# A change to a kernel

A Trainium2 kernel in raw Bass. Each change is traced through the code before it is run; then its result is given, and at the end why.

## The inputs

From the reference program:

~~~python
kernel_name = 'mk_hybrid_d1_jaxref_r4_0a09bd'
~~~

The reference program's inputs, by name, type and shape:

~~~text
L0_attn_a_sequence: float32 [1, 4096, 256]
L0_attn_a_A: float32 [256, 16]
L0_attn_a_W_B: float32 [16, 256]
L0_attn_a_b_B: float32 [16]
L0_attn_a_W_C: float32 [16, 256]
L0_attn_a_b_C: float32 [16]
L0_attn_a_W_Delta: float32 [1, 256]
L0_attn_a_b_Delta: float32 [1]
L0_attn_a_bias_Delta: float32 [1]
L0_attn_b_Wq: float32 [256, 256]
L0_attn_b_bq: float32 [256]
L0_attn_b_Wk: float32 [256, 256]
L0_attn_b_bk: float32 [256]
L0_attn_b_Wv: float32 [256, 256]
L0_attn_b_bv: float32 [256]
L0_attn_b_Wo: float32 [256, 256]
L0_attn_b_bo: float32 [256]
L0_ffn_theta: float32 [256, 256]
L0_ffn_phi: float32 [256, 256]
L0_ffn_theta_noise: float32 [256, 256]
L0_ffn_phi_noise: float32 [256, 256]
~~~

## The kernel

This version passes the check below. Parts that the changes do not touch are left out, as marked.

~~~python
from contextlib import ExitStack
import numpy as np
import concourse.bass as bass
from concourse import mybir
F32 = mybir.dt.float32
BF16 = mybir.dt.bfloat16
ACT = mybir.ActivationFunctionType
ALU = mybir.AluOpType
AXX = mybir.AxisListType.X
P = 128
S = 4096
D = 256
DH = D // P
NT = S // P
TPC = 4
CH = TPC * P
NC = S // CH
NS = 16
CPT = P // NS
NJ = D // CPT
NJH = NJ // DH
SC = 1024
NSC = S // SC
TPS = SC // P
H = 16
DK = D // H
EPS = 1e-5
NPART = 3
Q_SLOTS = (0, 0, 0, 1, 1, 2)
K_SLOTS = (0, 1, 2, 0, 1, 0)
KR = DK * len(Q_SLOTS)
KM = KR + NPART
SCALE = 0.25
# ... lines 34 to 40 stand in the diff
MROW_STEP = 60
TWO_PI = 2 * np.pi
C1, C2 = 6.28125, float(np.float32(TWO_PI - 6.28125))
C3 = TWO_PI - C1 - C2
ROUND = 1.5 * 2 ** 23
PI_IN = 3.1415925
class Chain:
    def __init__(self, eng, done, base=0):
        self.eng, self.done, self.base, self.n = eng, done, base, 0
    def link(self, ins):
        ins.then_inc(self.done, 1)
        self.n += 1
        self.eng.wait_ge(self.done, self.base + self.n)
class Mem:
    pass
def make_sems(nc, ctx, stage, names):
    return [ctx.enter_context(nc.semaphore(f"{stage}_{n}")) for n in names.split()]
def looped(eng, n, body):
    with eng.Fori(0, n - 1) as i:
        body(i, True)
    body(n - 1, False)
def wait_apart(eng, sem, value, passed):
    eng.wait_ge(sem, value)
    eng.sem_inc(passed, 1)
def layer_stats(nc, mem, tile):
    return nc.vector.bn_stats(mem.six[:, tile, :], mem.x[:, tile, :])
def aggregate_stats(nc, mem, done):
    for t in range(NT):
        last = nc.vector.bn_aggr(mem.mv[:, t, :], mem.six[:, t, :])
    last.then_inc(done, 1)
def norm_tiles(nc, mem, chunk, done):
    for k in range(TPC):
        t = chunk * TPC + k
        last = nc.vector.tensor_scalar(mem.xn[:, k, :], mem.x[:, t, :], mem.mv[:, t, 0:1],
                                       mem.rstd[:, t, 0:1], ALU.subtract, ALU.mult)
    last.then_inc(done, 1)
def transpose_chunk(nc, out, src, ident):
    for h in range(DH):
        for k in range(TPC):
            last = nc.tensor.transpose(out[:, h, k * P:(k + 1) * P], src[:, k, h * P:(h + 1) * P], ident[:])
    return last
def norm_and_project(nc, mem, io):
    with ExitStack() as ctx:
        def sb(name, shape, dt):
            return ctx.enter_context(nc.sbuf_tensor(name, shape, dt))
        w_bcd = sb("w_bcd", [P, DH, 3, P], F32)
        bias = sb("bias_bcd", [P, 4], F32)
# ... lines 88 to 93 left out
        tp = ctx.enter_context(nc.psum_tensor("np_tp", [P, DH, CH], F32))
        pb = ctx.enter_context(nc.psum_tensor("np_proj", [P, 3, CH], F32))
        (loaded, consts, pool_step, dve_step, stats_done, std_ready, gather_done, xn_ready, t_ready, xnt_ready,
         hi_ready, rest_ready, mid_ready, lo_ready, proj_ready, proj_read, neg_ready, exp_ready, ln_ready) = make_sems(
# ... lines 98 to 100 left out
        with nc.Block() as block:
            @block.sync
            def _(sp):
                xv = io.x.rearrange("a (t p) d -> (a p) t d", p=P)
                for q in range(4):
                    sp.dma_start(mem.x[:, 8 * q:8 * q + 8, :], xv[:, 8 * q:8 * q + 8, :]).then_inc(x_loaded[q], 16)
                sp.dma_start(w_bcd[:], io.w_bcd.rearrange("(h p) j c -> p h j c", p=P)).then_inc(loaded, 16)
                sp.dma_start(bias[:], io.bias_bcd).then_inc(loaded, 16)
                sp.dma_start(mem.a_scale[:], io.a_tiles).then_inc(loaded, 16)
# ... lines 110 to 175 left out
            def _(act):
# ... lines 177 to 191 left out
                nc.scalar.activation(soft[:], soft[:], ACT.Ln, bias=1.0).then_inc(ln_ready, 1)
            @block.tensor
            def _(pe):
                pe.wait_ge(consts, 1)
                pe.wait_ge(loaded, 48)
                pe.wait_ge(xn_ready, 1)
                transpose_chunk(nc, tp, mem.xn, mem.ident).then_inc(t_ready, 1)
                def chunk(i, more):
                    pe.wait_ge(xnt_ready, i + 1)
                    for n in range(3):
                        for h in range(DH):
                            last = nc.tensor.matmul(pb[:, n, :], w_bcd[:, h, n, :], xnt[:, h, :],
                                                    start=(h == 0), stop=(h == DH - 1))
                    last.then_inc(proj_ready, 1)
                    if more:
                        pe.wait_ge(xn_ready, i + 2)
                        pe.wait_ge(proj_read, i + 1)
                        transpose_chunk(nc, tp, mem.xn, mem.ident).then_inc(t_ready, 1)
                looped(pe, NC, chunk)
def selective_scan(nc, mem):
    with ExitStack() as ctx:
        def sb(name, shape, dt):
            return ctx.enter_context(nc.sbuf_tensor(name, shape, dt))
# ... lines 215 to 222 left out
        ty = ctx.enter_context(nc.psum_tensor("y_tokens", [P, TPS, P], F32))
        (xr_ready, w_done, decay_ready, u_done, scan_done, carry_saved, hc_done, y_done, y_copied, y_turned,
         x_added, act_passed, pool_passed) = make_sems(
# ... lines 226 to 231 left out
        with nc.Block() as block:
            @block.tensor
            def _(pe):
                def spread_x(c, j, n):
                    pe.wait_ge(w_done, n + 1)
                    for b in range(SC // CH):
                        for part in range(NPART):
                            last = nc.tensor.matmul(
                                xr[:, j % 2, b * CH:(b + 1) * CH], mem.spread[:, j % NJH, :],
                                mem.xp[:, part, j // NJH, bass.ds(c * SC + b * CH, CH)],
                                start=(part == 0), stop=(part == NPART - 1))
                    last.then_inc(xr_ready, 1)
                def turn_y(k):
                    pe.wait_ge(y_copied, k)
                    pe.wait_ge(x_added, k)
                    for t in range(TPS):
                        last = nc.tensor.transpose(ty[:, t, :], ysb[:, t * P:(t + 1) * P], mem.ident[:])
                    last.then_inc(y_turned, 1)
# ... lines 250 to 259 stand in the diff
                        g, r = jj // 4, jj % 4
                        for b in range(SC // CH):
                            last = nc.tensor.matmul(
                                yb[32 * g:32 * g + 32, b * CH:(b + 1) * CH], mem.gather[:, j, :],
                                hc[:, j % 2, b * CH:(b + 1) * CH], start=(r == 0), stop=(r == 3),
                                tile_position=(0, 32 * g))
                        last.then_inc(y_done, 1)
# ... lines 267 to 272 stand in the diff
            def _(act):
                act.sem_inc(scan_done, 2)
                act.sem_inc(y_turned, 1)
                def copy_y(k):
                    act.wait_ge(y_done, k * NJH + 2)
                    act.wait_ge(y_turned, k)
                    nc.scalar.activation(ysb[:], yb[:], ACT.Copy).then_inc(y_copied, 1)
                def chunk(c, first, last_chunk):
                    for j in range(NJ):
                        wait_apart(act, scan_done, c * NJ + j + 1, act_passed)
                        nc.scalar.activation(decay[:, j % 2, :], mem.delta[:, bass.ts(c, SC)], ACT.Exp,
                                             scale=mem.a_scale[:, j:j + 1]).then_inc(decay_ready, 1)
                        if j % NJH == 2 and not (first and j < NJH):
                            copy_y(c * DH + j // NJH)
# ... lines 287 to 289 left out
            def _(dve):
                dve.sem_inc(w_done, 2)
                dve.sem_inc(x_added, 1)
                def add_y(k, tile, half):
                    dve.wait_ge(y_turned, k + 1)
                    xs = mem.x[:, bass.ds(tile, TPS), half * P:(half + 1) * P]
                    nc.vector.tensor_tensor(xs, ty[:], xs, ALU.add).then_inc(x_added, 1)
                def chunk(c, first, last_chunk):
                    for j in range(NJ):
                        n, b = c * NJ + j, j % 2
                        dve.wait_ge(xr_ready, n + 1)
                        nc.vector.tensor_tensor(w[:, b, :], xr[:, b, :], mem.b_rep[:, bass.ts(c, SC)],
                                                ALU.mult).then_inc(w_done, 1)
                        dve.wait_ge(w_done, n + 3)
                        dve.wait_ge(decay_ready, n + 1)
                        nc.vector.scalar_tensor_tensor(u[:, b, :], decay[:, b, :], -1.0, w[:, b, :], ALU.add,
                                                       ALU.mult).then_inc(u_done, 1)
                        dve.wait_ge(u_done, n + 1)
                        dve.wait_ge(hc_done, n + 1)
                        dve.wait_ge(carry_saved, n + NJ - 1)
                        nc.vector.tensor_tensor_scan(st[:, b, :], decay[:, b, :], u[:, b, :], mem.carry[:, j:j + 1],
                                                     ALU.mult, ALU.add).then_inc(scan_done, 1)
# ... lines 312 to 319 left out
            def _(pool):
                pool.sem_inc(carry_saved, NJ)
                pool.sem_inc(hc_done, 2)
                pool.sem_inc(y_done, 2)
                def chunk(c, first, last_chunk):
                    for j in range(NJ):
                        n, b = c * NJ + j, j % 2
                        wait_apart(pool, scan_done, n + 3, pool_passed)
                        nc.gpsimd.tensor_copy(mem.carry[:, j:j + 1], st[:, b, SC - 1:SC]).then_inc(carry_saved, 1)
                        wait_apart(pool, y_done, n + 1, pool_passed)
                        nc.gpsimd.tensor_tensor(hc[:, b, :], st[:, b, :], mem.c_rep[:, bass.ts(c, SC)],
                                                ALU.mult).then_inc(hc_done, 1)
                chunks(pool, chunk)
def ffn_weights(nc, mem, io):
    with ExitStack() as ctx:
        def sb(name, shape, dt):
            return ctx.enter_context(nc.sbuf_tensor(name, shape, dt))
# ... lines 337 to 339 left out
        loaded, step, ready = make_sems(nc, ctx, "fw", "loaded step ready")
        with nc.Block() as block:
            @block.sync
            def _(sp):
                for n, (w, e) in enumerate(((io.theta, io.theta_noise), (io.phi, io.phi_noise))):
                    sp.dma_start(ang[:, :, n, :], w.rearrange("(h p) o -> p h o", p=P)).then_inc(loaded, 16)
                    sp.dma_start(noise[:, :, n, :], e.rearrange("(h p) o -> p h o", p=P)).then_inc(loaded, 16)
# ... lines 347 to 360 left out
            def _(act):
                act.wait_ge(ready, 1)
                nc.scalar.activation(mem.w_ffn[:], ang[:].rearrange("p h a o -> p h (a o)"), ACT.Sin)
def ffn(nc, mem, stage, out=None):
    with ExitStack() as ctx:
        xnt = ctx.enter_context(nc.sbuf_tensor(f"{stage}_xnt", [P, DH, CH], F32))
# ... lines 367 to 369 left out
        tp = ctx.enter_context(nc.psum_tensor(f"{stage}_tp", [P, DH, CH], F32))
        ri = ctx.enter_context(nc.psum_tensor(f"{stage}_ri", [P, TPC, 2, D], F32))
# ... lines 372 to 383 left out
                def chunk(i, more):
                    act.wait_ge(ri_ready, i + 1)
                    act.wait_ge(amp_ready, i + 1)
                    nc.scalar.activation(sq[:], ri[:], ACT.Square).then_inc(sq_ready, 1)
                    if more:
                        act.wait_ge(t_ready, i + 2)
                        nc.scalar.activation(xnt[:], tp[:], ACT.Copy).then_inc(xnt_ready, 1)
                    act.wait_ge(sum_ready, i + 1)
                    act.wait_ge(x_ready, i + 1)
                    nc.scalar.activation(amp[:], sq[:, :, 0, :], ACT.Sqrt).then_inc(amp_ready, 1)
# ... lines 394 to 420 left out
                def chunk(i, more):
                    pe.wait_ge(xnt_ready, i + 1)
                    if more:
                        pe.wait_ge(xn_ready, i + 2)
                    for k in range(TPC):
                        for h in range(DH):
                            last = nc.tensor.matmul(ri[:, k, :, :], xnt[:, h, k * P:(k + 1) * P], mem.w_ffn[:, h, :],
                                                    start=(h == 0), stop=(h == DH - 1))
                    last.then_inc(ri_ready, 1)
                    if more:
                        transpose_chunk(nc, tp, mem.xn, mem.ident).then_inc(t_ready, 1)
# ... lines 432 to 434 left out
                def _(sp):
                    ov = out.rearrange("a (t p) d -> (a p) t d", p=P)
                    with sp.Fori(0, NC) as i:
                        sp.wait_ge(x_ready, i + 2)
                        sp.dma_start(ov[:, bass.ts(i, TPC), :], mem.x[:, bass.ts(i, TPC), :]).then_inc(stored, 16)
                    sp.wait_ge(stored, 16 * NC)
def attention_project(nc, mem, io):
    with ExitStack() as ctx:
        def sb(name, shape, dt):
            return ctx.enter_context(nc.sbuf_tensor(name, shape, dt))
# ... lines 445 to 455 left out
        tp = ctx.enter_context(nc.psum_tensor("ap_tp", [P, DH, CH], F32))
        vb = ctx.enter_context(nc.psum_tensor("ap_v", [P, TPC, D], F32))
        qb = ctx.enter_context(nc.psum_tensor("ap_qk", [P, 2, 2, CH], F32))
# ... lines 459 to 461 left out
        stored = (stored0, stored1)
        NU = 2 * DH
        with nc.Block() as block:
# ... lines 465 to 499 left out
            def _(pool):
                with pool.Fori(0, NC) as i:
                    for n in range(NU):
                        g, b = i * NU + n, n % 2
                        pool.wait_ge(terms, g + 3)
                        nc.gpsimd.tensor_tensor(roped[:, b], term[:, b, 0], term[:, b, 1], ALU.add).then_inc(roped_ready, 1)
                        pool.wait_ge(hi_ready, g + 1)
                        nc.gpsimd.tensor_tensor(rest[:, b], roped[:, b], parts[:, b, 0],
                                                ALU.subtract).then_inc(rest_ready, 1)
            @block.vector
            def _(dve):
# ... lines 511 to 516 left out
                dve.wait_ge(loaded, 112)
# ... lines 518 to 521 left out
                def chunk(i, more):
                    if more:
                        dve.wait_ge(t_ready, i + 1)
                        norm_tiles(nc, mem, i + 1, xn_ready)
                    dve.wait_ge(v_ready, i + 1)
                    for k in range(TPC):
                        last = nc.vector.tensor_tensor(mem.v[:, i * TPC + k, :], vb[:, k, :], b_v[:], ALU.add)
                    last.then_inc(v_read, 1)
                    for n in range(NU):
# ... lines 531 to 534 left out
                        for r in range(2):
                            last = nc.vector.scalar_tensor_tensor(
                                term[:, b, r], qb[:, b, r], b_qk[:, a, r, h:h + 1], trig[:, r, bass.ts(i, CH)],
                                ALU.add, ALU.mult)
                        last.then_inc(terms, 1)
# ... lines 540 to 544 left out
            def _(pe):
                pe.wait_ge(xn_ready, 1)
                transpose_chunk(nc, tp, mem.xn, mem.ident).then_inc(t_ready, 1)
                pe.wait_ge(loaded, 112)
                def chunk(i, more):
                    pe.wait_ge(xnt_ready, i + 1)
                    pe.wait_ge(v_read, i + 1)
                    for k in range(TPC):
                        for h in range(DH):
                            last = nc.tensor.matmul(vb[:, k, :], xnt[:, h, k * P:(k + 1) * P], w_v[:, h, :],
                                                    start=(h == 0), stop=(h == DH - 1))
                    last.then_inc(v_ready, 1)
                    for n in range(NU):
                        a, half, b = n // DH, n % DH, n % 2
                        pe.wait_ge(terms, i * NU + n + 1)
                        for r in range(2):
                            for h in range(DH):
                                last = nc.tensor.matmul(qb[:, b, r, :], w_qk[:, a, r, h, half * P:(half + 1) * P],
                                                        xnt[:, h, :], start=(h == 0), stop=(h == DH - 1))
                        last.then_inc(qk_ready, 1)
                    if more:
                        pe.wait_ge(xn_ready, i + 2)
                        transpose_chunk(nc, tp, mem.xn, mem.ident).then_inc(t_ready, 1)
                looped(pe, NC, chunk)
def attention(nc, mem):
    with ExitStack() as ctx:
        def sb(name, shape, dt):
            return ctx.enter_context(nc.sbuf_tensor(name, shape, dt))
        q_rows = sb("q_rows", [P, 2, S], BF16)
# ... lines 574 to 607 stand in the diff
                body(2 * pair + 1, 1, False, False)
                body(2 * pair + 2, 0, False, False)
            body(H - 1, 1, False, True)
        with nc.Block() as block:
            @block.sync
            def _(sp):
                def load(rows, which, slots, h, par, cols, sem):
# ... lines 615 to 653 stand in the diff
                pool.wait_ge(ones_set, 1)
                nc.gpsimd.memset(k_rows[KR:P, :, :], 1.0).then_inc(ones_set, 1)
                pool.wait_ge(ones_set, 2)
                def copy_v(h, par):
                    nc.gpsimd.tensor_copy(v_ones[:, par, :, 0:DK], mem.v[:, :, bass.ds(h * DK, DK)]).then_inc(v_ready, 1)
                copy_v(0, 0)
                copy_v(1, 1)
                with pool.Fori(0, (H - 2) // 2) as pair:
# ... lines 662 to 761 stand in the diff
                        if t == NKT:
                            copy_block(h, 0)
                heads(act, head)
# ... lines 765 to 776 stand in the diff
                    steps.link(nc.vector.tensor_tensor(neg_rest[:], neg_max[:], neg_parts[:, 0, :], ALU.subtract))
# ... lines 778 to 867 stand in the diff
    with ExitStack() as ctx:
        def sb(name, shape, dt, where=ctx):
            return where.enter_context(nc.sbuf_tensor(name, shape, dt))
        mem = Mem()
        mem.x = sb("x_res", [P, NT, D], F32)
        mem.xn = sb("xn", [P, TPC, D], F32)
        mem.six = sb("bn_six", [P, NT, 6], F32)
        mem.mv = sb("mean_var", [P, NT, 2], F32)
        mem.rstd = sb("rstd", [P, NT, 1], F32)
        mem.ident = sb("ident", [P, P], F32)
        mem.ident_b = sb("ident_b", [P, P], BF16)
        mem.eps = sb("eps", [P, 1], F32)
        mem.w_ffn = sb("w_ffn", [P, DH, 2 * D], F32)
        with ExitStack() as scan:
            mem.xp = sb("x_parts", [P, NPART, DH, S], BF16, scan)
            mem.b_rep = sb("b_rep", [P, S], F32, scan)
            mem.c_rep = sb("c_rep", [P, S], F32, scan)
            mem.delta = sb("delta", [P, S], F32, scan)
            mem.a_scale = sb("a_scale", [P, NJ], F32, scan)
            mem.spread = sb("spread", [P, NJH, P], BF16, scan)
            mem.gather = sb("gather", [P, NJ, 32], F32, scan)
            mem.carry = sb("carry", [P, NJ], F32, scan)
            norm_and_project(nc, mem, io)
            selective_scan(nc, mem)
# ... lines 892 to 901 stand in the diff
    freq = (1.0 / np.float32(10000.0) ** (np.arange(0, DK, 2, dtype=np.float32) / np.float32(DK))).astype(np.float32)
    ang = (np.arange(S, dtype=np.float32)[None, :] * freq[:, None]).astype(np.float32)
    cos, sin = np.cos(ang), np.sin(ang)
    return np.stack([np.tile(np.concatenate([cos, cos]), (P // DK, 1)),
                     np.tile(np.concatenate([-sin, sin]), (P // DK, 1))]).astype(np.float32)
def kernel(**inputs):
    import concourse.bacc as bacc
    from concourse.bass_utils import run_bass_kernel_spmd
    a = {n.removeprefix("L0_"): np.asarray(v) for n, v in inputs.items()}
    heads = lambda w: w.reshape(*w.shape[:-1], H, 2, DK // 2)
    swap = lambda w: heads(w)[..., ::-1, :].reshape(w.shape)
    by_state = lambda w: np.tile(w.T, (1, CPT))
    arrays = {
# ... lines 915 to 926 left out
        "w_o": a["attn_b_Wo"], "b_o": np.tile(a["attn_b_bo"], (P, 1)),
# ... lines 928 to 930 left out
    io = Mem()
    arrays = {f"in_{name}": np.ascontiguousarray(value) for name, value in arrays.items()}
    for name, value in arrays.items():
        io.__dict__[name.removeprefix("in_")] = nc.dram_tensor(name, value.shape, F32, kind="ExternalInput").ap()
# ... lines 935 to 938 left out
~~~

## The check

Each version is built for the chip and then run in the instruction-level simulator with its race detector on. The run must end, and the outputs must be finite and agree with the reference within bounds. A version can fail by a data race, a semaphore race, a deadlock, NaN or inf, wrong values, a read of memory that it has not written, or a refusal by the build. The simulator fills memory that was never written with NaN and refuses most reads of bytes that still belong to an earlier tile.

## Change 1, to the kernel above

~~~diff
--- before.py
+++ after.py
@@ -34,7 +34,7 @@
 QH = S // 2
 NKT = S // P
 STEPS = 2 * NKT
-GW = 1024
+SB = 3
 VW = 32
 MAXU = NT * NC
 MAX_STEPS = 58
@@ -250,10 +250,10 @@
                 def chunk(c, first, last_chunk):
                     for j in range(NJ):
                         n, k, jj = c * NJ + j, c * DH + j // NJH, j % NJH
-                        if j < NJ - 1:
-                            spread_x(c, j + 1, n + 1)
+                        if j < NJ - 2:
+                            spread_x(c, j + 2, n + 2)
                         elif not last_chunk:
-                            spread_x(c + 1, 0, n + 1)
+                            spread_x(c + 1, j + 2 - NJ, n + 2)
                         pe.wait_ge(hc_done, n + 3)
                         if jj == 0 and not (first and j == 0):
                             pe.wait_ge(y_copied, k)
@@ -267,6 +267,7 @@
                         if jj == 2 and not (first and j < NJH):
                             turn_y(k)
                 spread_x(0, 0, 0)
+                spread_x(0, 1, 1)
                 chunks(pe, chunk)
                 turn_y(NSC * DH)
             @block.scalar
@@ -574,34 +575,28 @@
         k_rows = sb("k_rows", [P, 2, S], BF16)
         v_ones = sb("v_ones", [P, 2, NKT, VW], F32)
         prob = sb("prob", [P, 2, QH], F32)
-        acc_sb = sb("acc_sb", [P, CH], F32)
-        rec = sb("recip_sum", [P, 4, 4, 1], F32)
+        acc_sb = sb("acc_sb", [P, 2, CH], F32)
         part_max = sb("part_max", [P, NT, NC], F32)
         neg_max = sb("neg_max", [P, NT], F32)
         neg_rest = sb("neg_rest", [P, NT], F32)
         neg_parts = sb("neg_parts", [P, NPART, NT], BF16)
         max_rows = sb("max_rows", [NPART * NT, P], BF16)
-        sb_ = ctx.enter_context(nc.psum_tensor("scores", [P, 2, GW], F32))
+        sc = ctx.enter_context(nc.psum_tensor("scores", [P, SB, CH], F32))
         acc = ctx.enter_context(nc.psum_tensor("acc", [P, CH], F32))
-        mx = ctx.enter_context(nc.psum_tensor("max_scores", [P, 2, CH], F32))
-        aux = ctx.enter_context(nc.psum_tensor("aux", [P, CH], F32))
-        (q_lo, k_lo, k_hi, q_hi, ones_set, v_ready, max_ready, max_read, neg_ready, aux_full, aux_read, rows_moved,
-         s_ready, exp_done, pv_done, acc_read, split_step, rec_step) = make_sems(
-            nc, ctx, "at", "qlo klo khi qhi ones v maxready maxread neg auxfull auxread rows s exp pv accread split rec")
+        mx = ctx.enter_context(nc.psum_tensor("max_scores", [P, 2, 2, CH], F32))
+        (q_lo, k_lo, k_hi, q_hi, ones_set, v_ready, max_ready, max_read, neg_ready, max_turned, max_copied, rows_moved,
+         s_ready, exp_done, pv_done, acc_read, split_step, stored0, stored1) = make_sems(
+            nc, ctx, "at", "qlo klo khi qhi ones v maxready maxread neg maxturned maxcopied rows s exp pv accread "
+            "split stored0 stored1")
+        stored = (stored0, stored1)
         PIECE = 16 * len(Q_SLOTS)
         LO, HI = slice(0, QH), slice(QH, S)
+        turned = mx[:, 0, 0, :].bitcast(BF16)[0:NPART * NT, 0:P]
         units = ([(t, c) for t in range(NT // 2) for c in range(NC // 2)]
                  + [(t, c) for t in range(NT // 2) for c in range(NC // 2, NC)]
                  + [(t, c) for t in range(NT // 2, NT) for c in range(NC)])
-        def units_of(step):
-            lo, hi = (min(MAXU, MAXU * s // MAX_STEPS) for s in (step, step + 1))
-            return range(lo, hi)
-        def block_use(h, half):
-            if isinstance(h, int) and h == H - 1 and half == 1:
-                return 3 * h + 2
-            return 3 * h + 1 if half == 0 else 3 * h + 3
-        def max_use(h):
-            return 3 * h - 1 if not (isinstance(h, int) and h == 0) else 0
+        def units_until(step, quarter):
+            return min(MAXU, MAXU * (4 * step + quarter) // (4 * MAX_STEPS))
         def heads(eng, body):
             body(0, 0, True, False)
             with eng.Fori(0, (H - 2) // 2) as pair:
@@ -615,39 +610,52 @@
                     for n, part in enumerate(slots):
                         sp.dma_start(rows[n * DK:(n + 1) * DK, par, cols],
                                      mem.qk_parts[which, part, bass.ds(h * DK, DK), cols]).then_inc(sem, 16)
-                def load_lo(h, par):
-                    load(q_rows, 0, Q_SLOTS, h, par, LO, q_lo)
-                    if not isinstance(h, int) or h >= 2:
-                        sp.wait_ge(s_ready, (h - 2) * (2 * STEPS) + 2 * (STEPS * 3 // 4))
-                    load(k_rows, 1, K_SLOTS, h, par, LO, k_lo)
-                def load_hi(h, par):
-                    load(k_rows, 1, K_SLOTS, h, par, HI, k_hi)
-                    load(q_rows, 0, Q_SLOTS, h, par, HI, q_hi)
+                def store(h, half):
+                    sp.wait_ge(acc_read, 2 * h + half + 1)
+                    for j in range(4):
+                        sp.dma_start(mem.att_t[bass.ds(h * DK, DK), half * QH + j * CH:half * QH + (j + 1) * CH],
+                                     acc_sb[32 * j:32 * j + DK, half, :]).then_inc(stored[half], 16)
+                    sp.dma_start(mem.sums[bass.ds(h * NC + half * 4, 4), :],
+                                 acc_sb[DK:DK + 97:32, half, :]).then_inc(stored[half], 16)
                 def move_max(h, par):
-                    sp.wait_ge(aux_read, max_use(h) + 1)
+                    sp.wait_ge(max_copied, h + 1)
                     for n in range(NPART):
                         sp.dma_start(q_rows[KR + n:KR + n + 1, par, :].rearrange("o (t q) -> o t q", q=P),
                                      max_rows[n * NT:(n + 1) * NT, :]).then_inc(rows_moved, 16)
-                def head(h, par, loads=True):
+                def head(h, par, first=False, loads=True):
+                    if not first:
+                        store(h - 1, 1)
                     if loads:
-                        sp.wait_ge(s_ready, h * (2 * STEPS) + STEPS)
-                        load_lo(h + 2, par)
+                        sp.wait_ge(s_ready, h * (4 * STEPS) + 2 * STEPS)
+                        load(q_rows, 0, Q_SLOTS, h + 2, par, LO, q_lo)
+                    store(h, 0)
+                    if loads:
+                        sp.wait_ge(s_ready, h * (4 * STEPS) + 3 * STEPS)
+                        load(k_rows, 1, K_SLOTS, h + 2, par, LO, k_lo)
                     move_max(h + 1, 1 - par)
                     if loads:
-                        sp.wait_ge(s_ready, h * (2 * STEPS) + 2 * STEPS)
-                        load_hi(h + 2, par)
-                load_lo(0, 0)
-                load_hi(0, 0)
-                sp.wait_ge(max_ready, MAXU // 2 + 1)
-                load_lo(1, 1)
-                load_hi(1, 1)
+                        sp.wait_ge(s_ready, h * (4 * STEPS) + 4 * STEPS)
+                        load(k_rows, 1, K_SLOTS, h + 2, par, HI, k_hi)
+                        load(q_rows, 0, Q_SLOTS, h + 2, par, HI, q_hi)
+                for h in range(2):
+                    load(q_rows, 0, Q_SLOTS, h, h, LO, q_lo)
+                    load(k_rows, 1, K_SLOTS, h, h, LO, k_lo)
+                    load(k_rows, 1, K_SLOTS, h, h, HI, k_hi)
+                    load(q_rows, 0, Q_SLOTS, h, h, HI, q_hi)
+                    if h == 0:
+                        sp.wait_ge(max_ready, MAXU // 4 + 1)
                 move_max(0, 0)
-                head(0, 0)
+                head(0, 0, first=True)
                 with sp.Fori(0, (H - 4) // 2) as pair:
                     head(2 * pair + 1, 1)
                     head(2 * pair + 2, 0)
                 head(H - 3, 1)
                 head(H - 2, 0, loads=False)
+                store(H - 2, 1)
+                store(H - 1, 0)
+                store(H - 1, 1)
+                for s in stored:
+                    sp.wait_ge(s, 16 * 5 * H)
             @block.gpsimd
             def _(pool):
                 nc.gpsimd.memset(v_ones[:], 1.0).then_inc(ones_set, 1)
@@ -662,100 +670,87 @@
                     for par in range(2):
                         pool.wait_ge(pv_done, (2 * pair + par + 1) * STEPS)
                         copy_v(2 * pair + 2 + par, par)
-            def max_unit_pe(pe, h, par, n):
-                t, c = units[n]
-                if n == 0:
-                    pe.wait_ge(q_lo, (h + 1) * PIECE)
-                    pe.wait_ge(k_lo, (h + 1) * PIECE)
-                if (t, c) == (0, NC // 2):
-                    pe.wait_ge(k_hi, (h + 1) * PIECE)
-                if (t, c) == (NT // 2, 0):
-                    pe.wait_ge(q_hi, (h + 1) * PIECE)
-                u = h * MAXU + n
-                if not isinstance(u, int) or u >= 2:
-                    pe.wait_ge(max_read, u - 1)
-                nc.tensor.matmul(mx[:, n % 2, :], q_rows[0:KR, par, t * P:(t + 1) * P],
-                                 k_rows[0:KR, par, c * CH:(c + 1) * CH], start=True, stop=True).then_inc(max_ready, 1)
-            def turn_max_pe(pe, h):
-                use = max_use(h)
-                pe.wait_ge(neg_ready, h + 1)
-                if not isinstance(use, int) or use > 0:
-                    pe.wait_ge(aux_read, use)
-                nc.tensor.transpose(aux[:].bitcast(BF16)[0:NPART * NT, 0:P], neg_parts[:].rearrange("p s t -> p (s t)"),
-                                    mem.ident_b[:]).then_inc(aux_full, 1)
             @block.tensor
             def _(pe):
-                def scores(h, par, t, group):
-                    half, kt = t // NKT, t % NKT
-                    if t == 0 and group == 0:
+                def max_unit(h, par, n):
+                    t, c = units[n]
+                    if n == 0:
+                        pe.wait_ge(q_lo, (h + 1) * PIECE)
+                        pe.wait_ge(k_lo, (h + 1) * PIECE)
+                        if not isinstance(h, int) or h > 0:
+                            pe.wait_ge(max_copied, h)
+                    if (t, c) == (0, NC // 2):
+                        pe.wait_ge(k_hi, (h + 1) * PIECE)
+                    if (t, c) == (NT // 2, 0):
+                        pe.wait_ge(q_hi, (h + 1) * PIECE)
+                    pair = h * (MAXU // 2) + n // 2
+                    if n % 2 == 0 and (not isinstance(pair, int) or pair >= 2):
+                        pe.wait_ge(max_read, pair - 1)
+                    mm = nc.tensor.matmul(mx[:, n // 2 % 2, n % 2, :], q_rows[0:KR, par, t * P:(t + 1) * P],
+                                          k_rows[0:KR, par, c * CH:(c + 1) * CH], start=True, stop=True)
+                    if n % 2:
+                        mm.then_inc(max_ready, 1)
+                def turn_max(h):
+                    pe.wait_ge(neg_ready, h + 1)
+                    nc.tensor.transpose(turned, neg_parts[:].rearrange("p s t -> p (s t)"),
+                                        mem.ident_b[:]).then_inc(max_turned, 1)
+                def scores(h, par, t, j):
+                    half, kt, n = t // NKT, t % NKT, 4 * t + j
+                    if n == 0:
                         pe.wait_ge(rows_moved, (h + 1) * 16 * NPART)
-                    g = h * (2 * STEPS) + 2 * t + group
-                    if not isinstance(g, int) or g >= 2:
-                        pe.wait_ge(exp_done, g - 1)
-                    for b in range(GW // CH):
-                        q0 = half * QH + group * GW + b * CH
-                        last = nc.tensor.matmul(sb_[:, group, b * CH:(b + 1) * CH],
-                                                k_rows[0:KM, par, kt * P:(kt + 1) * P],
-                                                q_rows[0:KM, par, q0:q0 + CH], start=True, stop=True)
-                    last.then_inc(s_ready, 1)
-                def turn_block(h, half):
-                    pe.wait_ge(acc_read, 2 * h + half + 1)
-                    pe.wait_ge(aux_read, block_use(h, half))
-                    for i in range(4):
-                        last = nc.tensor.transpose(aux[:, i * P:(i + 1) * P], acc_sb[:, i * P:(i + 1) * P], mem.ident[:])
-                    last.then_inc(aux_full, 1)
+                    ago = 1 if n == 0 else SB
+                    done = h * (4 * STEPS) + n + 1 - ago
+                    if not isinstance(done, int) or done > 0:
+                        pe.wait_ge(exp_done, done)
+                    q0 = half * QH + j * CH
+                    nc.tensor.matmul(sc[:, n % SB, :], k_rows[0:KM, par, kt * P:(kt + 1) * P],
+                                     q_rows[0:KM, par, q0:q0 + CH], start=True, stop=True).then_inc(s_ready, 1)
                 def head(h, par, first, last_head):
                     for t in range(STEPS):
                         half, kt = t // NKT, t % NKT
-                        todo = [] if last_head else list(units_of(t))
-                        for group in range(2):
+                        for j in range(4):
+                            if j == 3:
+                                if t == 0:
+                                    pe.wait_ge(v_ready, h + 1)
+                                if kt == 0 and not (first and t == 0):
+                                    pe.wait_ge(acc_read, 2 * h + half)
+                                pe.wait_ge(exp_done, h * (4 * STEPS) + 4 * t + 4)
+                                for i in range(4):
+                                    last = nc.tensor.matmul(acc[32 * i:32 * i + VW, :], v_ones[:, par, kt, :],
+                                                            prob[:, t % 2, i * CH:(i + 1) * CH], start=(kt == 0),
+                                                            stop=(kt == NKT - 1), tile_position=(0, 32 * i))
+                                last.then_inc(pv_done, 1)
                             if t < STEPS - 1:
-                                scores(h, par, t + 1, group)
+                                scores(h, par, t + 1, j)
                             elif not last_head:
-                                scores(h + 1, 1 - par, 0, group)
-                            part = todo[:(len(todo) + 1) // 2] if group == 0 else todo[(len(todo) + 1) // 2:]
-                            for n in part:
-                                max_unit_pe(pe, h + 1, 1 - par, n)
-                        if t == 0:
-                            pe.wait_ge(v_ready, h + 1)
-                        if kt == 0 and not (first and t == 0):
-                            pe.wait_ge(acc_read, 2 * h + half)
-                        pe.wait_ge(exp_done, h * (2 * STEPS) + 2 * t + 2)
-                        for j in range(4):
-                            last = nc.tensor.matmul(acc[32 * j:32 * j + VW, :], v_ones[:, par, kt, :],
-                                                    prob[:, t % 2, j * CH:(j + 1) * CH], start=(kt == 0),
-                                                    stop=(kt == NKT - 1), tile_position=(0, 32 * j))
-                        last.then_inc(pv_done, 1)
-                        if t == 2 and not first:
-                            turn_block(h - 1, 1)
-                        if t == NKT + 2:
-                            turn_block(h, 0)
+                                scores(h + 1, 1 - par, 0, j)
+                            if not last_head:
+                                for n in range(units_until(t, j), units_until(t, j + 1)):
+                                    max_unit(h + 1, 1 - par, n)
                         if t == MROW_STEP and not last_head:
-                            turn_max_pe(pe, h + 1)
+                            turn_max(h + 1)
                 pe.wait_ge(ones_set, 2)
                 for n in range(MAXU):
-                    max_unit_pe(pe, 0, 0, n)
-                turn_max_pe(pe, 0)
-                for group in range(2):
-                    scores(0, 0, 0, group)
+                    max_unit(0, 0, n)
+                turn_max(0)
+                for j in range(4):
+                    scores(0, 0, 0, j)
                 heads(pe, head)
-                turn_block(H - 1, 1)
             @block.scalar
             def _(act):
                 def copy_block(h, half):
                     act.wait_ge(pv_done, h * STEPS + (half + 1) * NKT)
-                    if half == 1:
-                        act.wait_ge(aux_full, block_use(h, 0) + 1)
-                    elif not isinstance(h, int) or h >= 1:
-                        act.wait_ge(aux_full, block_use(h - 1, 1) + 1)
-                    nc.scalar.activation(acc_sb[:], acc[:], ACT.Copy).then_inc(acc_read, 1)
+                    if not isinstance(h, int) or h > 0:
+                        act.wait_ge(stored[half], h * (16 * 5))
+                    nc.scalar.activation(acc_sb[:, half, :], acc[:], ACT.Copy).then_inc(acc_read, 1)
                 def head(h, par, first, last_head):
                     for t in range(STEPS):
                         if not (first and t < 2):
                             act.wait_ge(pv_done, h * STEPS + t - 1)
-                        for group in range(2):
-                            act.wait_ge(s_ready, h * (2 * STEPS) + 2 * t + group + 1)
-                            nc.scalar.activation(prob[:, t % 2, group * GW:(group + 1) * GW], sb_[:, group, :], ACT.Exp,
+                        for j in range(4):
+                            n = 4 * t + j
+                            act.wait_ge(s_ready, h * (4 * STEPS) + n + 1)
+                            nc.scalar.activation(prob[:, t % 2, j * CH:(j + 1) * CH], sc[:, n % SB, :], ACT.Exp,
                                                  scale=SCALE).then_inc(exp_done, 1)
                         if t == 0 and not first:
                             copy_block(h - 1, 1)
@@ -765,12 +760,12 @@
                 copy_block(H - 1, 1)
             @block.vector
             def _(dve):
-                def max_unit(h, n):
-                    t, c = units[n]
-                    dve.wait_ge(max_ready, h * MAXU + n + 1)
-                    nc.vector.tensor_reduce(part_max[:, t, c:c + 1], mx[:, n % 2, :], AXX, ALU.max).then_inc(max_read, 1)
+                def max_pair(h, m):
+                    t, c = units[2 * m]
+                    dve.wait_ge(max_ready, h * (MAXU // 2) + m + 1)
+                    nc.vector.tensor_reduce(part_max[:, t, c:c + 2], mx[:, m % 2, :, :], AXX, ALU.max).then_inc(max_read, 1)
                 def split_max(h):
-                    dve.wait_ge(max_read, (h + 1) * MAXU)
+                    dve.wait_ge(max_read, (h + 1) * (MAXU // 2))
                     steps = Chain(dve, split_step, h * 4)
                     steps.link(nc.vector.tensor_reduce(neg_max[:], part_max[:], AXX, ALU.max, negate=True))
                     steps.link(nc.vector.tensor_copy(neg_parts[:, 0, :], neg_max[:]))
@@ -778,90 +773,101 @@
                     steps.link(nc.vector.tensor_copy(neg_parts[:, 1, :], neg_rest[:]))
                     nc.vector.tensor_tensor(neg_parts[:, 2, :], neg_rest[:], neg_parts[:, 1, :],
                                             ALU.subtract).then_inc(neg_ready, 1)
-                def copy_max(h):
-                    if not isinstance(h, int) or h >= 1:
-                        dve.wait_ge(rows_moved, h * 16 * NPART)
-                    dve.wait_ge(aux_full, max_use(h) + 1)
-                    nc.vector.tensor_copy(max_rows[:], aux[:].bitcast(BF16)[0:NPART * NT, 0:P]).then_inc(aux_read, 1)
-                def normalise(h, half):
-                    dve.wait_ge(aux_full, block_use(h, half) + 1)
-                    blk = aux[:].rearrange("p (i j c) -> p i j c", i=4, j=4)
-                    nc.vector.reciprocal(rec[:], blk[:, :, :, DK:DK + 1]).then_inc(rec_step, 1)
-                    dve.wait_ge(rec_step, 2 * h + half + 1)
-                    dst = mem.att[:, half * NKT // 2:(half + 1) * NKT // 2, bass.ds(h * DK, DK)]
-                    nc.vector.tensor_tensor(dst.rearrange("p (j i) c -> p i j c", i=4), blk[:, :, :, 0:DK],
-                                            rec[:].to_broadcast([P, 4, 4, DK]), ALU.mult).then_inc(aux_read, 1)
+                    if not isinstance(h, int) or h > 0:
+                        dve.wait_ge(rows_moved, h * (16 * NPART))
+                    dve.wait_ge(max_turned, h + 1)
+                    nc.vector.tensor_copy(max_rows[:], turned).then_inc(max_copied, 1)
                 def head(h, par, first, last_head):
-                    for t in range(STEPS):
-                        if not last_head:
-                            for n in units_of(t):
-                                max_unit(h + 1, n)
-                        if t == MAX_STEPS - 1 and not last_head:
-                            split_max(h + 1)
-                        if t == 2 and not first:
-                            normalise(h - 1, 1)
-                        if t == NKT + 2:
-                            normalise(h, 0)
                     if not last_head:
-                        copy_max(h + 1)
-                for n in range(MAXU):
-                    max_unit(0, n)
+                        for m in range(MAXU // 2):
+                            max_pair(h + 1, m)
+                        split_max(h + 1)
+                for m in range(MAXU // 2):
+                    max_pair(0, m)
                 split_max(0)
-                copy_max(0)
                 heads(dve, head)
-                normalise(H - 1, 1)
 def attention_output(nc, mem, io):
     with ExitStack() as ctx:
-        w_o = ctx.enter_context(nc.sbuf_tensor("w_o", [P, DH, D], F32))
-        b_o = ctx.enter_context(nc.sbuf_tensor("b_o", [P, 1, D], F32))
-        att = ctx.enter_context(nc.sbuf_tensor("att_chunk", [P, TPC, D], F32))
-        att_t = ctx.enter_context(nc.sbuf_tensor("att_t", [P, DH, CH], F32))
-        tp = ctx.enter_context(nc.psum_tensor("ao_tp", [P, DH, CH], F32))
-        ob = ctx.enter_context(nc.psum_tensor("ao_out", [P, TPC, D], F32))
-        (loaded, bias_added, att_ready, t_ready, att_t_ready, o_ready, x_ready, dve_passed) = make_sems(
-            nc, ctx, "ao", "loaded bias att t attt o x passed")
+        def sb(name, shape, dt):
+            return ctx.enter_context(nc.sbuf_tensor(name, shape, dt))
+        w_o = sb("w_o", [P, DH, D], F32)
+        b_o = sb("b_o", [P, 1, D], F32)
+        att = sb("att_all", [P, DH, S], F32)
+        att_n = sb("att_norm", [P, 2, DH, CH], F32)
+        sums = sb("sums_all", [P, CH], F32)
+        recip = sb("sums_recip", [P, CH], F32)
+        to_rows = sb("to_rows", [P, DH, NC, P], F32)
+        bc = ctx.enter_context(nc.psum_tensor("recip_rows", [P, 2, DH, CH], F32))
+        ob = ctx.enter_context(nc.psum_tensor("ao_out", [P, 2, TPC, D], F32))
+        (loaded, sums_loaded, one_hot, bias_added, recip_ready, rows_ready, att_ready, o_ready, x_ready,
+         dve_passed) = make_sems(
+            nc, ctx, "ao", "loaded sumsloaded onehot bias recip rows att o x passed")
+        att_loaded = make_sems(nc, ctx, "ao", " ".join(f"att{i}" for i in range(NC)))
         with nc.Block() as block:
             @block.sync
             def _(sp):
-                sp.dma_start(w_o[:], io.w_o.rearrange("(h p) o -> p h o", p=P)).then_inc(loaded, 16)
-                sp.dma_start(b_o[:, 0, :], io.b_o).then_inc(loaded, 16)
+                sp.dma_start(sums[:], mem.sums).then_inc(sums_loaded, 16)
+                for i in range(NC):
+                    sp.dma_start(att[:, :, i * CH:(i + 1) * CH],
+                                 mem.att_t[:, i * CH:(i + 1) * CH].rearrange("(h p) t -> p h t", p=P)).then_inc(att_loaded[i], 16)
+                    if i == 0:
+                        sp.dma_start(w_o[:], io.w_o.rearrange("(h p) o -> p h o", p=P)).then_inc(loaded, 16)
+                        sp.dma_start(b_o[:, 0, :], io.b_o).then_inc(loaded, 16)
             @block.gpsimd
             def _(pool):
+                nc.gpsimd.memset(to_rows[:], 0.0).then_inc(one_hot, 1)
+                pool.wait_ge(one_hot, 1)
+                v = to_rows[:].rearrange("p h c (a r) -> p h c a r", r=DK)
+                nc.gpsimd.affine_select(out=v, in_=v, compare_op=ALU.not_equal, fill=1.0, base=0,
+                                        pattern=[[-NC * H // DH, DH], [-1, NC], [-NC, H // DH], [0, DK]],
+                                        channel_multiplier=1).then_inc(one_hot, 1)
                 pool.wait_ge(loaded, 32)
                 with pool.Fori(0, NC) as i:
                     xs = mem.x[:, bass.ts(i, TPC), :]
                     nc.gpsimd.tensor_tensor(xs, xs, b_o[:].to_broadcast([P, TPC, D]), ALU.add).then_inc(bias_added, 1)
-            @block.scalar
-            def _(act):
-                nc.scalar.activation(att[:], mem.att[:, 0:TPC, :], ACT.Copy).then_inc(att_ready, 1)
-                def chunk(i, more):
-                    act.wait_ge(t_ready, i + 1)
-                    if more:
-                        nc.scalar.activation(att[:], mem.att[:, bass.ts(i + 1, TPC), :], ACT.Copy).then_inc(att_ready, 1)
-                    nc.scalar.activation(att_t[:], tp[:], ACT.Copy).then_inc(att_t_ready, 1)
-                looped(act, NC, chunk)
             @block.tensor
             def _(pe):
+                def rows(i):
+                    if i >= 2:
+                        pe.wait_ge(att_ready, i - 1)
+                    for h in range(DH):
+                        last = nc.tensor.matmul(bc[:, i % 2, h, :], to_rows[:, h, i, :], recip[:], start=True, stop=True)
+                    last.then_inc(rows_ready, 1)
+                pe.wait_ge(one_hot, 2)
+                pe.wait_ge(recip_ready, 1)
+                rows(0)
                 pe.wait_ge(loaded, 32)
-                pe.sem_inc(x_ready, 1)
-                with pe.Fori(0, NC) as i:
+                for i in range(NC):
+                    if i < NC - 1:
+                        rows(i + 1)
                     pe.wait_ge(att_ready, i + 1)
-                    transpose_chunk(nc, tp, att, mem.ident).then_inc(t_ready, 1)
-                    pe.wait_ge(att_t_ready, i + 1)
-                    pe.wait_ge(x_ready, i + 1)
+                    if i >= 2:
+                        pe.wait_ge(x_ready, i - 1)
                     for k in range(TPC):
                         for h in range(DH):
-                            last = nc.tensor.matmul(ob[:, k, :], att_t[:, h, k * P:(k + 1) * P], w_o[:, h, :],
-                                                    start=(h == 0), stop=(h == DH - 1))
+                            last = nc.tensor.matmul(ob[:, i % 2, k, :], att_n[:, i % 2, h, k * P:(k + 1) * P],
+                                                    w_o[:, h, :], start=(h == 0), stop=(h == DH - 1))
                     last.then_inc(o_ready, 1)
             @block.vector
             def _(dve):
-                with dve.Fori(0, NC) as i:
+                def normalise(i):
+                    dve.wait_ge(att_loaded[i], 16)
+                    dve.wait_ge(rows_ready, i + 1)
+                    if i >= 2:
+                        dve.wait_ge(o_ready, i - 1)
+                    nc.vector.tensor_tensor(att_n[:, i % 2], bc[:, i % 2], att[:, :, i * CH:(i + 1) * CH],
+                                            ALU.mult).then_inc(att_ready, 1)
+                dve.wait_ge(sums_loaded, 16)
+                nc.vector.reciprocal(recip[:], sums[:]).then_inc(recip_ready, 1)
+                normalise(0)
+                for i in range(NC):
+                    if i < NC - 1:
+                        normalise(i + 1)
                     dve.wait_ge(bias_added, i + 1)
                     dve.wait_ge(o_ready, i + 1)
-                    xs = mem.x[:, bass.ts(i, TPC), :]
-                    nc.vector.tensor_tensor(xs, ob[:], xs, ALU.add).then_inc(x_ready, 1)
-                    wait_apart(dve, x_ready, i + 2, dve_passed)
+                    xs = mem.x[:, i * TPC:(i + 1) * TPC, :]
+                    nc.vector.tensor_tensor(xs, ob[:, i % 2], xs, ALU.add).then_inc(x_ready, 1)
+                    dve.wait_ge(x_ready, i + 1)
                     for k in range(TPC):
                         layer_stats(nc, mem, i * TPC + k)
 def hybrid_kernel(nc, io, out):
@@ -892,10 +898,13 @@
         ffn_weights(nc, mem, io)
         ffn(nc, mem, "f1")
         mem.qk_parts = nc.dram_tensor("qk_parts", [2, NPART, D, S], BF16, kind="Internal").ap()
-        mem.v = sb("v_all", [P, NKT, D], F32)
+        attn = ExitStack()
+        mem.v = sb("v_all", [P, NKT, D], F32, attn)
         attention_project(nc, mem, io)
-        mem.att = sb("att", [P, NT, D], F32)
+        mem.att_t = nc.dram_tensor("att_t", [D, S], F32, kind="Internal").ap()
+        mem.sums = nc.dram_tensor("att_sums", [H * NC, CH], F32, kind="Internal").ap()
         attention(nc, mem)
+        attn.close()
         attention_output(nc, mem, io)
         ffn(nc, mem, "f2", out)
 def rope_tables():
~~~

### Trace

1. Hunks in order.
 - Constants: `GW` goes, `SB = 3` comes.
 - Scan: `spread_x` runs two items ahead instead of one (`xr` slots, `w_done`, `xr_ready`).
 - Attention set-up: `acc_sb` gains a half index; PSUM `scores` is 3 slots of one bank, `mx` is 2x2 banks, `aux` goes; `turned` aliases `mx`; semaphores are renamed.
 - Sync queue: `store` to DRAM, loads re-spaced, `move_max` on `max_copied`.
 - PE: paired max units, quarter-step scores, PV before the fourth score; `turn_block` goes.
 - ACT: four exps per step, `copy_block` on `stored`. DVE: `max_pair`, copy inside `split_max`, `normalise` goes.
 - `attention_output`: rewritten with one-hot rows, reciprocal sums, static loops.
 - Top level: `attn` stack, DRAM `att_t` and `sums`.

2. Scan. Does item n+2 overwrite `xr` while item n is read? `spread_x(c, j + 2, n + 2)` waits `w_done` n+3. With the initial `dve.sem_inc(w_done, 2)`, n+3 means items 0..n have been multiplied. Slot (j+2)%2 is the slot of item n. At j=30 and 31 the next chunk gets j+2-NJ = 0 and 1, and NJ=32 keeps parity. The starting calls wait 1 and 2, met by the initial 2.
 Can the extra lookahead deadlock? PE at item n needs w of n, which lies behind scan n-1 on DVE. That scan needs `hc_done` n, so hc through n-3, which needs y items PE already issued. The last chunk skips its last two spreads. The hidden `add_y` placement must already follow scan n, since `turn_y` follows y of n, which needs hc of n. No cycle arises.

3. PSUM in attention: `scores` 3 banks, `acc` 1, `mx` 4, in all 8 of 8. Output stage: `bc` is 2·2·512·4 = 8 KiB and `ob` 2·4·256·4 = 8 KiB, again 8 banks.

4. Score slots. Three slots do not divide 256 scores per head: n=255 uses slot 0 and the next head's n=0 uses slot 0 too. Is that covered? `ago = 1 if n == 0 else SB` gives a wait of h·256, all exps of earlier heads. Then n=1 (slot 1, last used by 253) and n=2 (slot 2, last used by 254) are covered by the same wait. In the middle, n=100 waits 98, so exps 0..97 are done and slot 1 is free. For h=0, n=3 waits 1.

5. Progress of PE and ACT. At step t, PE issues scores 4t+4..4t+6, needing exps through 4t+3. ACT's step t needs PV t-2, issued already. Then `pe.wait_ge(exp_done, h * (4 * STEPS) + 4 * t + 4)` precedes PV t, and score 4t+7 needs exp 4t+4, whose ACT step waits only for PV t-1. At t=63 the next head's n=0 needs exp 255, whose score was issued at t=62. The copies of `acc` come after exps of t=0 and t=32, while PE asks for `acc_read` only before PV, so the order closes.

6. Max pairs. MAXU=256, 128 pairs per head. Units come in c runs starting even, so units 2m and 2m+1 share t, and `part_max[:, t, c:c + 2]` matches `mx[:, m % 2, :, :]` reduced to [P,2]. Only the odd matmul increments; the Trainium skill's TensorE page states that matmuls complete in program order. Pair 2 waits `max_read` 1, freeing slot 0. Pair 128 waits 127 and also `max_copied` 1. By t=57, j=3 the count is 256·232/232 = 256, before `turn_max` at 60.

7. `turned` lies in bank 0 of `mx`. Could the transpose hit a live read? PE waits `neg_ready`, which DVE raises after `dve.wait_ge(max_read, (h + 1) * (MAXU // 2))`. DVE then copies after `max_turned`; the next head's n=0 waits `max_copied`. So bank 0 has one user at a time. The view is 96 by 128 BF16, from a BF16 input, with even runs. `max_rows` is protected by `rows_moved` h·48.

8. Loads. PIECE=96. The head-1 loads wait `max_ready` 65, meaning units 128 and 129 ran, so PE has already passed `q_hi` 96. Later, Q low for h+2 waits 128 scores (half 0 finished), K low 192 (t through 47), high parts 256. PE's waits for h+1 were passed at t=0, about 14 and about 29. `move_max(h + 1)` writes the other parity, whose head h-1 scores are behind earlier waits; in head 14 the wait is `acc_read` 29 in `store(h, 0)`.

9. Stores. Five DMAs give 80 per block. ACT's `copy_block(h, half)` waits `stored[half]` h·80, exactly all earlier blocks, and the following store waits for that copy. In the loop's first trip head 1 calls `copy_block(0, 1)` with threshold 0, harmless on an unused half. Partitions 16:113:32 are 16, 48, 80, 112, four rows for `sums` rows h·8+half·4..+3. These hold the ones columns, since `copy_v` fills only 0:DK. The step is in dim 0 of a DMA, the place the DMA page assigns to partitions. The final waits of 1280 each cover all 16 heads before the block ends, so the DRAM reads later are ordered.
 Does the sync queue stall? Store (h-1,1) needs the copy at t=0 of head h, store (h,0) the copy at t=32, then 192 scores, then the turn at t=60, then 256 scores at t=62. That order is PE's own order.

10. One-hot. `to_rows` seen as p,h,c,a,r with value p-64h-c-8a; `-NC * H // DH` is -64. Not equal keeps the zero, equal fills 1. So row p = 8·(8h+a)+c is chosen for feature h·128+16a+r, whose head is 8h+a. That matches `sums`. The memset is waited before `affine_select`, and PE waits `one_hot` 2. The view has four free dims, within the 4-D layout described on the SBUF page.

11. Output pipeline. `rows(i)` for i≥2 waits `att_ready` i-1, so normalise i-2 has read `bc[i%2]`. `normalise(i)` waits `o_ready` i-1, freeing `att_n`. PE at i≥2 waits `x_ready` i-1, freeing `ob[i%2]`. First trip: rows 0, rows 1, att 1, matmuls 0; DVE normalise 0, normalise 1, add 0. Last trip i=7: no new rows, `att_ready` 8, `x_ready` 6. No cycle, and PE and DVE use different banks. The multiply has one PSUM input and one SBUF input. Each of the eight `att_loaded` semaphores serves one DMA; `sums`, `w_o` and `b_o` are waited in full.

12. Allocation: `attn` is closed after `attention`, when nothing above it remains, so `mem.v` is freed; `mem.att` has no reader left in the printed lines. The new output buffers come to about 55 KiB beside a 32 KiB `mem.x`, with no tight total.

13. Weighing. No fault was found. The riskiest accesses are the score slot at the head boundary, closed by `ago = 1 if n == 0 else SB`, and `turned` inside `mx`, closed by `neg_ready` and `pe.wait_ge(max_copied, h)`. Some doubt remains over the builder's treatment of the stepped partition slice and the five-dim select. The forecast is a pass.

Verdict before the run: it passes the check (chance of passing: 82 in 100).

### Result

The version passed the check.

## Why change 1 passed

A near version deadlocked:

~~~text
DeadlockException: Deadlock detected!
simulate(): machine quiescent with 31 timeline(s) still parked — deadlock:
  core 0 I-12244: parked on SemWait { wait: SyncWait { sync_type: semaphore, id: 183, ant_name: Some("at_s"), wait_mode: sem_ge_imm, wait_value: Some(256), wait_reg: None }, receive_overhead_ns: 8 }
  core 0 I-15856: parked on SemWait { wait: SyncWait { sync_type: semaphore, id: 177, ant_name: Some("at_maxready"), wait_mode: sem_ge_reg, wait_value: None, wait_reg: Some("DVE_tmp_15853") }, receive_overhead_ns: 7 }
[cut]
~~~

From that version to this one:

~~~diff
--- before.py
+++ after.py
@@ -734,5 +734,5 @@
                     max_unit(0, 0, n)
                 turn_max(0)
-                for j in range(SB):
+                for j in range(4):
                     scores(0, 0, 0, j)
                 heads(pe, head)
~~~

The easiest place to break is the count of scores issued before `heads(pe, head)`. During step t, PE issues the scores of step t+1, so nothing inside `head` issues step 0 of head 0. The prologue `for j in range(4):` with `scores(0, 0, 0, j)` must supply all four, although only `SB = 3` slots exist. The fourth fits: n=3 reuses slot 0 after `exp_done` 1, and ACT runs that exp on `s_ready` 1 with no `pv_done` wait in the first two steps.

The near version primed three. Head 0 then issues 3 + 63·4 = 255 scores. ACT's exp n=255 waits `s_ready` 256. At t=63, PE's `scores(h + 1, 1 - par, 0, j)` with n=0 has `ago = 1` and waits `exp_done` 256. ACT needs the next PE score and PE needs that exp, so neither moves.

The message shows I-12244 parked on `at_s` at 256. ACT and the sync queue both wait for that immediate, so it is likely one of them. I-15856 carries a DVE register and waits on `at_maxready`, likely for head 2's max pairs, which PE would issue during head 1 and no longer reaches.

The deciding rule, that a `wait_ge` needs increments that add up to at least its threshold, comes from the code; the message confirms it.

The trace in hindsight. The forecast was right. Step 5 carried the verdict for the PE and ACT loop: it follows steps t, t+1 and the head boundary at 255 correctly. It does not count the prologue, though; step 4's "For h=0, n=3 waits 1" is the only touch on the fourth primed score, and it shows that this score can proceed, not that it must be issued.

Step 2's placement of `add_y` rested on left-out lines, and step 12 rested on printed lines only for readers of `mem.att`. The pass settles for the simulator the open doubts about the stepped slice in `store` and the select with four free dims; a chip run of either is not run.

To carry over. When a software-pipelined loop whose body issues the next step's items during each step changes its slot count and its items per step separately, check that the prologue issues one whole step of items, not one per slot, by adding the issued total up to the last threshold of the first full pass (here 256); the earlier ones can all be met by a prologue that is short.
